# A change to a kernel

A Trainium2 kernel in raw Bass. Each change is traced through the code before it is run; then its result is given, and at the end why.

## The inputs

From the reference program:

~~~python
kernel_name = 'mk_dlrm_tower_d1_rec_r8_303dd6'
~~~

The reference program's inputs, by name, type and shape:

~~~text
dense_ctx: float32 [1024, 16]
ids: int32 [1024, 32]
tbl_0: float32 [12500, 64]
tbl_1: float32 [125000, 64]
tbl_2: float32 [1000, 64]
tbl_3: float32 [12500, 64]
tbl_4: float32 [12500, 64]
tbl_5: float32 [125000, 64]
tbl_6: float32 [12500, 64]
tbl_7: float32 [125000, 64]
tbl_8: float32 [1000, 64]
tbl_9: float32 [1000, 64]
tbl_10: float32 [1000, 64]
tbl_11: float32 [1000, 64]
tbl_12: float32 [1250, 64]
tbl_13: float32 [1000, 64]
tbl_14: float32 [1250, 64]
tbl_15: float32 [12500, 64]
tbl_16: float32 [1250, 64]
tbl_17: float32 [1000, 64]
tbl_18: float32 [12500, 64]
tbl_19: float32 [1250, 64]
tbl_20: float32 [12500, 64]
tbl_21: float32 [12500, 64]
tbl_22: float32 [1250, 64]
tbl_23: float32 [1000, 64]
tbl_24: float32 [1250, 64]
tbl_25: float32 [1250, 64]
tbl_26: float32 [1000, 64]
tbl_27: float32 [1000, 64]
tbl_28: float32 [1000, 64]
tbl_29: float32 [1000, 64]
tbl_30: float32 [1000, 64]
tbl_31: float32 [1000, 64]
W_top1: float32 [512, 512]
b_top1: float32 [512]
W_top2: float32 [512, 256]
b_top2: float32 [256]
W_top3: float32 [256, 1]
L0_rec_kernel: float32 [64, 496, 64]
~~~

## The kernel

This version passes the check below.

~~~python
from contextlib import ExitStack
import numpy as np
import concourse.bass as bass
from concourse import mybir
F32 = mybir.dt.float32
F32R = mybir.dt.float32r
I32 = mybir.dt.int32
ALU = mybir.AluOpType
ACT = mybir.ActivationFunctionType
AX_X = mybir.AxisListType.X
P = 128
FIELDS = 32
EMBED = 64
BATCH = 1024
DENSE = 16
HID1, HID2 = 512, 256
TILES = BATCH // P
PAIRS = FIELDS * (FIELDS - 1) // 2
BANK = 8
FULL = 2 * BANK
GROUP = 4
GROUPS = FIELDS // GROUP
AHEAD = 3
DSLOTS = AHEAD + 1
CHUNK = BANK
CHUNKS = PAIRS // CHUNK
KSLOTS = 4
USLOTS = 3
K_AHEAD = 3
def pair(j, i):
    return j * (j - 1) // 2 + i
def plan_blocks():
    groups = []
    for g in range(GROUPS):
        blocks = []
        for j in range(GROUP * g, GROUP * g + GROUP):
            if j == 0:
                continue
            if j > FULL:
                blocks += [[(j, 0, FULL)], [(j, FULL, j - FULL)]]
            elif blocks and sum(n for _, _, n in blocks[-1]) + j <= FULL:
                blocks[-1].append((j, 0, j))
            else:
                blocks.append([(j, 0, j)])
        groups.append(blocks)
    return groups
GROUP_BLOCKS = plan_blocks()
BLOCKS = [b for g in GROUP_BLOCKS for b in g]
NB = len(BLOCKS)
FIRST = [sum(len(b) for b in GROUP_BLOCKS[:g]) for g in range(GROUPS + 1)]
WIDTH = [sum(n for _, _, n in b) for b in BLOCKS]
START = [sum(WIDTH[:k]) for k in range(NB + 1)]
FULLS = [k for k in range(NB) if WIDTH[k] == FULL]
ON_ACT = set(FULLS[1:13])
NA = len(ON_ACT)
NV = NB - NA
A_INDEX = {k: n for n, k in enumerate(sorted(ON_ACT))}
V_INDEX = {k: n for n, k in enumerate(k for k in range(NB) if k not in ON_ACT)}
assert NB % USLOTS == 0 and NA % 2 == 0 and NV % 2 == 0
MLP_AT = {3: 0, 4: 1, 5: 2, 6: 3}
def chunks_for(k):
    return -(-START[min(k, NB - 1) + 1] // CHUNK)
def turn_block(g):
    return min(FIRST[g] + USLOTS, FIRST[g + 1]) - 1
def build(nc, ids, tables, k_pairs, dense, w1, b1, w2, b2, w3, ident, out):
    with ExitStack() as ctx:
        def sb(name, shape, dt=F32):
            return ctx.enter_context(nc.sbuf_tensor(name, shape, dt))
        def sem(name):
            return ctx.enter_context(nc.semaphore(name))
        k_split = sb("k_split", [P, PAIRS * EMBED], F32R)
        k_raw = sb("k_raw", [EMBED, KSLOTS, CHUNK * EMBED])
        emb = [sb(f"emb{u}", [P, FIELDS * EMBED]) for u in range(2)]
        split_t = sb("split_t", [P, 2, GROUP // 2, 2, P], F32R)
        twice_t = sb("twice_t", [P, DSLOTS, GROUP // 2, 2, 2, P], F32R)
        prod_v = sb("prod_v", [P, 2, FULL * EMBED])
        prod_a = sb("prod_a", [P, 2, FULL * EMBED])
        h0 = [sb(f"h0_{u}", [P, 512]) for u in range(2)]
        h0_t = sb("h0_t", [P, 4, P])
        h1_t = sb("h1_t", [P, 4, P])
        h2_t = sb("h2_t", [P, 2, P])
        y_row = sb("y_row", [1, P])
        w1_sb = sb("w1_sb", [P, 4, HID1])
        w2_sb = sb("w2_sb", [P, 4, HID2])
        w3_sb = sb("w3_sb", [P, 2])
        b1_sb = sb("b1_sb", [P, 4])
        b2_sb = sb("b2_sb", [P, 2])
        id_sb = sb("id_sb", [P, P])
        ids_all = sb("ids_all", [P, TILES, FIELDS], I32)
        ids_now = [sb(f"ids_now{u}", [P, FIELDS], I32) for u in range(2)]
        u_ps = [ctx.enter_context(nc.psum_tensor(f"u_ps{s}", [P, FULL * EMBED], F32)) for s in range(USLOTS)]
        t_ps = ctx.enter_context(nc.psum_tensor("t_ps", [P, 512], F32))[:, 0:GROUP // 2 * P].rearrange(
            "p (m b) -> p m b", b=P)
        mlp_ps = ctx.enter_context(nc.psum_tensor("mlp_ps", [P, 4, P], F32))
        ids_loaded = sem("ids_loaded")
        ids_copied = sem("ids_copied")
        id_loaded = sem("id_loaded")
        weights_loaded = sem("weights_loaded")
        dense_loaded = [sem(f"dense_loaded{u}") for u in range(2)]
        gathered = [[sem(f"gathered{u}_{g}") for g in range(GROUPS)] for u in range(2)]
        k_loaded = [sem(f"k_loaded{s}") for s in range(KSLOTS)]
        k_hi_done = sem("k_hi_done")
        k_lo_done = sem("k_lo_done")
        transposed = sem("transposed")
        hi_done = sem("hi_done")
        lo_done = sem("lo_done")
        doubled = [sem(f"doubled{s}") for s in range(DSLOTS)]
        u_ready = sem("u_ready")
        multiplied = sem("multiplied")
        summed_v = sem("summed_v")
        summed_a = sem("summed_a")
        mlp_mm = sem("mlp_mm")
        mlp_out = sem("mlp_out")
        stored = sem("stored")
        block = ctx.enter_context(nc.Block())
        @block.gpsimd
        def _(pool):
            pool.wait_ge(ids_loaded, 16)
            copies_register = pool.alloc_register("copies")
            def tile(t, u):
                copies = t + 1
                if not isinstance(t, int):
                    pool.reg_mov(copies_register, t + 1)
                    copies = pool.snap(copies_register)
                nc.gpsimd.tensor_copy(ids_now[u][:], ids_all[:, t, :]).then_inc(ids_copied, 1)
                pool.wait_ge(ids_loaded, 16)
                pool.wait_ge(ids_copied, copies)
                for f in range(FIELDS):
                    nc.gpsimd.indirect_dma_start(
                        emb[u][:, f * EMBED:(f + 1) * EMBED], None, tables[f],
                        bass.IndirectOffsetOnAxis(ap=ids_now[u][:, f:f + 1], axis=0),
                    ).then_inc(gathered[u][f // GROUP], 16)
            tile(0, 0)
            tile(1, 1)
            with pool.Fori(1, TILES // 2) as it:
                for u in range(2):
                    t = 2 * it + u
                    pool.wait_ge(multiplied, (t - 1) * NB)
                    tile(t, u)
        @block.sync
        def _(sp):
            sp.dma_start(ids_all[:], ids.rearrange("(t p) f -> p t f", p=P)).then_inc(ids_loaded, 16)
            sp.dma_start(id_sb[:], ident).then_inc(id_loaded, 16)
            def double(t, g):
                sp.wait_ge(lo_done, t * GROUPS + g + 1)
                for parity in range(2):
                    for half in range(2):
                        sp.dma_start(
                            twice_t[half * EMBED:(half + 1) * EMBED, g % DSLOTS, :, parity].bitcast(F32),
                            split_t[parity * EMBED:(parity + 1) * EMBED, g % 2].bitcast(F32),
                        ).then_inc(doubled[g % DSLOTS], 16)
            def load_dense(t, u):
                sp.dma_start(h0[u][:, PAIRS:], dense[bass.ts(t, P), :]).then_inc(dense_loaded[u], 16)
            def tile(t, u, last=False):
                for g in range(GROUPS):
                    if g + AHEAD < GROUPS:
                        double(t, g + AHEAD)
                    elif not last:
                        double(t + 1, g + AHEAD - GROUPS)
                    if g == 1:
                        load_dense(t, u)
            for g in range(AHEAD):
                double(0, g)
            sp.dma_start(w1_sb[:], w1.rearrange("(c p) n -> p c n", p=P)).then_inc(weights_loaded, 16)
            sp.dma_start(w2_sb[:], w2.rearrange("(c p) n -> p c n", p=P)).then_inc(weights_loaded, 16)
            sp.dma_start(w3_sb[:], w3).then_inc(weights_loaded, 16)
            sp.dma_start(b1_sb[:], b1).then_inc(weights_loaded, 16)
            sp.dma_start(b2_sb[:], b2).then_inc(weights_loaded, 16)
            tile(0, 0)
            with sp.Fori(1, TILES - 1, 2) as t1:
                for d in range(2):
                    tile(t1 + d, (1 + d) % 2)
            tile(TILES - 1, (TILES - 1) % 2, last=True)
            sp.wait_ge(stored, 16 * TILES)
        @block.scalar
        def _(act):
            act.sem_inc(mlp_out, 1)
            def load_k(c):
                act.dma_start(
                    k_raw[:, c % KSLOTS], k_pairs[:, c * CHUNK * EMBED:(c + 1) * CHUNK * EMBED],
                ).then_inc(k_loaded[c % KSLOTS], 16)
            k_next = [0]
            def round_k(upto):
                while k_next[0] < min(upto, CHUNKS):
                    c = k_next[0]
                    act.wait_ge(k_loaded[c % KSLOTS], 16 * (c // KSLOTS + 1))
                    nc.scalar.activation(
                        k_split[0:EMBED, c * CHUNK * EMBED:(c + 1) * CHUNK * EMBED], k_raw[:, c % KSLOTS], ACT.Copy,
                    ).then_inc(k_hi_done, 1)
                    if c >= 2 and c - 2 + KSLOTS < CHUNKS:
                        act.wait_ge(k_lo_done, c - 1)
                        load_k(c - 2 + KSLOTS)
                    k_next[0] += 1
            def round_group(t, g, reused=True):
                act.wait_ge(transposed, t * GROUPS + g + 1)
                if reused:
                    before = g - 2 if g >= 2 else g - 2 + GROUPS
                    turn = (t if g >= 2 else t - 1) * (GROUPS // DSLOTS) + before // DSLOTS
                    act.wait_ge(doubled[before % DSLOTS], 64 * (turn + 1))
                nc.scalar.activation(split_t[:, g % 2, :, 0], t_ps, ACT.Copy).then_inc(hi_done, 1)
            def sum_block(t, u, k):
                act.wait_ge(multiplied, t * NB + k + 1)
                s = A_INDEX[k] % 2
                for n in range(WIDTH[k]):
                    product = prod_a[:, s, n * EMBED:(n + 1) * EMBED]
                    last = nc.scalar.activation(product, product, ACT.Copy,
                                                accum_out=h0[u][:, START[k] + n:START[k] + n + 1])
                last.then_inc(summed_a, 1)
            def mlp_step(t, step):
                act.wait_ge(mlp_mm, 4 * t + step + 1)
                if step == 0:
                    last = nc.scalar.activation(h0_t[:], mlp_ps[:], ACT.Copy)
                elif step == 1:
                    for m in range(4):
                        last = nc.scalar.activation(h1_t[:, m], mlp_ps[:, m], ACT.Relu, bias=b1_sb[:, m:m + 1])
                elif step == 2:
                    for m in range(2):
                        last = nc.scalar.activation(h2_t[:, m], mlp_ps[:, m], ACT.Relu, bias=b2_sb[:, m:m + 1])
                else:
                    act.wait_ge(stored, 16 * t)
                    last = nc.scalar.activation(y_row[:], mlp_ps[0:1, 0], ACT.Copy)
                last.then_inc(mlp_out, 1)
                if step == 3:
                    act.wait_ge(mlp_out, 4 * t + 5)
                    act.dma_start(out[:, bass.ts(t, P)], y_row[:]).then_inc(stored, 16)
            def tile(t, u, first=False, last=False):
                for g in range(GROUPS):
                    if first:
                        round_k(chunks_for(FIRST[g] + K_AHEAD))
                    if not first and g in MLP_AT:
                        mlp_step(t - 1, MLP_AT[g])
                    for k in range(FIRST[g], FIRST[g + 1]):
                        if first:
                            round_k(chunks_for(k + K_AHEAD + 1))
                        if k in ON_ACT:
                            sum_block(t, u, k)
                        if k == turn_block(g):
                            if g + AHEAD < GROUPS:
                                round_group(t, g + AHEAD)
                            elif not last:
                                round_group(t + 1, g + AHEAD - GROUPS)
            for c in range(KSLOTS):
                load_k(c)
            round_k(chunks_for(0))
            for g in range(AHEAD):
                round_group(0, g, reused=g >= 2)
            act.wait_ge(weights_loaded, 80)
            tile(0, 0, first=True)
            with act.Fori(1, TILES - 1, 2) as t1:
                for d in range(2):
                    tile(t1 + d, (1 + d) % 2)
            tile(TILES - 1, (TILES - 1) % 2, last=True)
            for step in range(4):
                mlp_step(TILES - 1, step)
        @block.vector
        def _(dve):
            k_next = [0]
            def split_k(upto):
                while k_next[0] < min(upto, CHUNKS):
                    c = k_next[0]
                    cols = slice(c * CHUNK * EMBED, (c + 1) * CHUNK * EMBED)
                    dve.wait_ge(k_hi_done, c + 1)
                    nc.vector.tensor_tensor(k_split[EMBED:P, cols], k_raw[:, c % KSLOTS],
                                            k_split[0:EMBED, cols].bitcast(F32), ALU.subtract).then_inc(k_lo_done, 1)
                    k_next[0] += 1
            def split_group(t, g):
                dve.wait_ge(hi_done, t * GROUPS + g + 1)
                nc.vector.tensor_tensor(split_t[:, g % 2, :, 1], t_ps,
                                        split_t[:, g % 2, :, 0].bitcast(F32), ALU.subtract).then_inc(lo_done, 1)
            def multiply(t, u, k):
                dve.wait_ge(u_ready, t * NB + k + 1)
                if k in ON_ACT:
                    a = A_INDEX[k]
                    if a >= 2 or not isinstance(t, int) or t > 0:
                        dve.wait_ge(summed_a, t * NA + a - 1)
                    product = prod_a[:, a % 2]
                else:
                    v = V_INDEX[k]
                    if v >= 2 or not isinstance(t, int) or t > 0:
                        dve.wait_ge(summed_v, t * NV + v - 1)
                    product = prod_v[:, v % 2]
                at = 0
                for j, i, n in BLOCKS[k]:
                    cols = slice(at * EMBED, (at + n) * EMBED)
                    last = nc.vector.tensor_tensor(product[:, cols], u_ps[k % USLOTS][:, cols],
                                                   emb[u][:, i * EMBED:(i + n) * EMBED], ALU.mult)
                    at += n
                last.then_inc(multiplied, 1)
            def sum_block(t, u, k):
                dve.wait_ge(multiplied, t * NB + k + 1)
                product = prod_v[:, V_INDEX[k] % 2, 0:WIDTH[k] * EMBED]
                nc.vector.tensor_reduce(h0[u][:, START[k]:START[k] + WIDTH[k]],
                                        product.rearrange("p (n e) -> p n e", e=EMBED), AX_X, ALU.add,
                                        ).then_inc(summed_v, 1)
            def tile(t, u, first=False, last=False):
                pending = None
                for g in range(GROUPS):
                    for k in range(FIRST[g], FIRST[g + 1]):
                        if first:
                            split_k(chunks_for(k + K_AHEAD))
                        if k == FIRST[g + 1] - 1:
                            if g + AHEAD < GROUPS:
                                split_group(t, g + AHEAD)
                            elif not last:
                                split_group(t + 1, g + AHEAD - GROUPS)
                        multiply(t, u, k)
                        if pending is not None:
                            sum_block(t, u, pending)
                            pending = None
                        if k not in ON_ACT:
                            pending = k
                if pending is not None:
                    sum_block(t, u, pending)
            split_k(chunks_for(0))
            for g in range(AHEAD):
                split_group(0, g)
            tile(0, 0, first=True)
            with dve.Fori(1, TILES - 1, 2) as t1:
                for d in range(2):
                    tile(t1 + d, (1 + d) % 2)
            tile(TILES - 1, (TILES - 1) % 2, last=True)
        @block.tensor
        def _(pe):
            def transpose_group(t, g, u):
                turn = (t // 2 if isinstance(t, int) else (t - u) // 2) + 1
                pe.wait_ge(gathered[u][g], 16 * GROUP * turn)
                if g > 0 or not isinstance(t, int) or t > 0:
                    pe.wait_ge(lo_done, t * GROUPS + g)
                for m in range(GROUP // 2):
                    f = GROUP * g + 2 * m
                    last = nc.tensor.transpose(t_ps[:, m], emb[u][:, f * EMBED:(f + 2) * EMBED], id_sb[:])
                last.then_inc(transposed, 1)
            def block_u(t, k):
                if k >= USLOTS or not isinstance(t, int) or t > 0:
                    pe.wait_ge(multiplied, t * NB + k + 1 - USLOTS)
                at = 0
                for j, i, n in BLOCKS[k]:
                    slot = j // GROUP % DSLOTS
                    done = 0
                    while done < n:
                        m = min(n - done, BANK - (at + done) % BANK)
                        dst = u_ps[k % USLOTS][:, (at + done) * EMBED:(at + done + m) * EMBED]
                        src = k_split[:, (pair(j, i) + done) * EMBED:(pair(j, i) + done + m) * EMBED]
                        for part in range(2):
                            last = nc.tensor.matmul(dst, twice_t[:, slot, j % GROUP // 2, j % 2, part], src,
                                                    start=(part == 0), stop=(part == 1))
                        done += m
                    at += n
                last.then_inc(u_ready, 1)
            def mlp_step(t, u, step):
                pe.wait_ge(mlp_out, 4 * t + step + 1)
                if step == 0:
                    pe.wait_ge(summed_v, (t + 1) * NV)
                    pe.wait_ge(summed_a, (t + 1) * NA)
                    turn = (t // 2 if isinstance(t, int) else (t - u) // 2) + 1
                    pe.wait_ge(dense_loaded[u], 16 * turn)
                    for c in range(4):
                        last = nc.tensor.transpose(mlp_ps[:, c], h0[u][:, c * P:(c + 1) * P], id_sb[:])
                elif step == 1:
                    for m in range(4):
                        for c in range(4):
                            last = nc.tensor.matmul(mlp_ps[:, m], w1_sb[:, c, m * P:(m + 1) * P], h0_t[:, c],
                                                    start=(c == 0), stop=(c == 3))
                elif step == 2:
                    for m in range(2):
                        for c in range(4):
                            last = nc.tensor.matmul(mlp_ps[:, m], w2_sb[:, c, m * P:(m + 1) * P], h1_t[:, c],
                                                    start=(c == 0), stop=(c == 3))
                else:
                    for c in range(2):
                        last = nc.tensor.matmul(mlp_ps[0:1, 0], w3_sb[:, c:c + 1], h2_t[:, c],
                                                start=(c == 0), stop=(c == 1))
                last.then_inc(mlp_mm, 1)
            def tile(t, u, first=False, last=False):
                for g in range(GROUPS):
                    if not first and g in MLP_AT:
                        mlp_step(t - 1, 1 - u, MLP_AT[g])
                    pe.wait_ge(doubled[g % DSLOTS], 64 * (t * (GROUPS // DSLOTS) + g // DSLOTS + 1))
                    for k in range(FIRST[g], FIRST[g + 1]):
                        if first:
                            pe.wait_ge(k_lo_done, chunks_for(k))
                        block_u(t, k)
                        if k == turn_block(g):
                            if g + AHEAD < GROUPS:
                                transpose_group(t, g + AHEAD, u)
                            elif not last:
                                transpose_group(t + 1, g + AHEAD - GROUPS, 1 - u)
            pe.wait_ge(id_loaded, 16)
            for g in range(AHEAD):
                transpose_group(0, g, 0)
            pe.wait_ge(weights_loaded, 80)
            tile(0, 0, first=True)
            with pe.Fori(1, TILES - 1, 2) as t1:
                for d in range(2):
                    tile(t1 + d, (1 + d) % 2)
            tile(TILES - 1, (TILES - 1) % 2, last=True)
            for step in range(4):
                mlp_step(TILES - 1, (TILES - 1) % 2, step)
def by_partition(v):
    return np.ascontiguousarray(np.asarray(v).reshape(-1, P).T)
def kernel(**inputs):
    import concourse.bacc as bacc
    from concourse.bass_utils import run_bass_kernel_spmd
    order = [i * (2 * FIELDS - i - 1) // 2 + j - i - 1 for j in range(FIELDS) for i in range(j)]
    w1 = np.asarray(inputs["W_top1"])
    k = np.asarray(inputs["L0_rec_kernel"])
    arrays = {
        "ids": np.asarray(inputs["ids"]),
        "k_pairs": np.ascontiguousarray(k[:, order, :]).reshape(EMBED, PAIRS * EMBED),
        "dense": np.asarray(inputs["dense_ctx"]),
        "w1": np.concatenate([w1[:PAIRS][order], w1[PAIRS:]], axis=0),
        "b1": by_partition(inputs["b_top1"]),
        "w2": np.asarray(inputs["W_top2"]),
        "b2": by_partition(inputs["b_top2"]),
        "w3": by_partition(inputs["W_top3"]),
        "ident": np.eye(P, dtype=np.float32),
    }
    for f in range(FIELDS):
        arrays[f"tbl_{f}"] = np.asarray(inputs[f"tbl_{f}"])
    nc = bacc.Bacc("TRN2", target_bir_lowering=False, num_devices=1)
    ap = {n: nc.dram_tensor(n, a.shape, mybir.dt.from_np(a.dtype), kind="ExternalInput").ap()
          for n, a in arrays.items()}
    out = nc.dram_tensor("out", (1, BATCH), F32, kind="ExternalOutput").ap()
    build(nc, ap["ids"], [ap[f"tbl_{f}"] for f in range(FIELDS)], ap["k_pairs"], ap["dense"],
          ap["w1"], ap["b1"], ap["w2"], ap["b2"], ap["w3"], ap["ident"], out)
    r = run_bass_kernel_spmd(nc, [arrays], core_ids=[0])
    return r.results[0]["out"].reshape(BATCH, 1)
~~~

## The check

Each version is built for the chip and then run in the instruction-level simulator with its race detector on. The run must end, and the outputs must be finite and agree with the reference within bounds. A version can fail by a data race, a semaphore race, a deadlock, NaN or inf, wrong values, a read of memory that it has not written, or a refusal by the build. The simulator fills memory that was never written with NaN and refuses most reads of bytes that still belong to an earlier tile.

## Change 1, to the kernel above

~~~diff
--- before.py
+++ after.py
@@ -37,7 +37,8 @@
             if j == 0:
                 continue
             if j > FULL:
-                blocks += [[(j, 0, FULL)], [(j, FULL, j - FULL)]]
+                n = BANK if j - BANK <= FULL else FULL
+                blocks += [[(j, 0, n)], [(j, n, j - n)]]
             elif blocks and sum(n for _, _, n in blocks[-1]) + j <= FULL:
                 blocks[-1].append((j, 0, j))
             else:
@@ -50,13 +51,12 @@
 FIRST = [sum(len(b) for b in GROUP_BLOCKS[:g]) for g in range(GROUPS + 1)]
 WIDTH = [sum(n for _, _, n in b) for b in BLOCKS]
 START = [sum(WIDTH[:k]) for k in range(NB + 1)]
-FULLS = [k for k in range(NB) if WIDTH[k] == FULL]
-ON_ACT = set(FULLS[1:13])
-NA = len(ON_ACT)
-NV = NB - NA
-A_INDEX = {k: n for n, k in enumerate(sorted(ON_ACT))}
-V_INDEX = {k: n for n, k in enumerate(k for k in range(NB) if k not in ON_ACT)}
-assert NB % USLOTS == 0 and NA % 2 == 0 and NV % 2 == 0
+PSLOTS = 4
+ACT_SHARE = 0.40
+ON_ACT = [round(w * ACT_SHARE) for w in WIDTH]
+assert NB % USLOTS == 0 and 2 * NB % PSLOTS == 0
+def product_slot(u, k):
+    return (u * NB + k) % PSLOTS
 MLP_AT = {3: 0, 4: 1, 5: 2, 6: 3}
 def chunks_for(k):
     return -(-START[min(k, NB - 1) + 1] // CHUNK)
@@ -73,8 +73,7 @@
         emb = [sb(f"emb{u}", [P, FIELDS * EMBED]) for u in range(2)]
         split_t = sb("split_t", [P, 2, GROUP // 2, 2, P], F32R)
         twice_t = sb("twice_t", [P, DSLOTS, GROUP // 2, 2, 2, P], F32R)
-        prod_v = sb("prod_v", [P, 2, FULL * EMBED])
-        prod_a = sb("prod_a", [P, 2, FULL * EMBED])
+        prod = sb("prod", [P, PSLOTS, FULL * EMBED])
         h0 = [sb(f"h0_{u}", [P, 512]) for u in range(2)]
         h0_t = sb("h0_t", [P, 4, P])
         h1_t = sb("h1_t", [P, 4, P])
@@ -200,9 +199,8 @@
                 nc.scalar.activation(split_t[:, g % 2, :, 0], t_ps, ACT.Copy).then_inc(hi_done, 1)
             def sum_block(t, u, k):
                 act.wait_ge(multiplied, t * NB + k + 1)
-                s = A_INDEX[k] % 2
-                for n in range(WIDTH[k]):
-                    product = prod_a[:, s, n * EMBED:(n + 1) * EMBED]
+                for n in range(ON_ACT[k]):
+                    product = prod[:, product_slot(u, k), n * EMBED:(n + 1) * EMBED]
                     last = nc.scalar.activation(product, product, ACT.Copy,
                                                 accum_out=h0[u][:, START[k] + n:START[k] + n + 1])
                 last.then_inc(summed_a, 1)
@@ -232,13 +230,12 @@
                     for k in range(FIRST[g], FIRST[g + 1]):
                         if first:
                             round_k(chunks_for(k + K_AHEAD + 1))
-                        if k in ON_ACT:
-                            sum_block(t, u, k)
-                        if k == turn_block(g):
+                        if k == min(turn_block(g) + 1, FIRST[g + 1] - 1):
                             if g + AHEAD < GROUPS:
                                 round_group(t, g + AHEAD)
                             elif not last:
                                 round_group(t + 1, g + AHEAD - GROUPS)
+                        sum_block(t, u, k)
             for c in range(KSLOTS):
                 load_k(c)
             round_k(chunks_for(0))
@@ -269,16 +266,10 @@
                                         split_t[:, g % 2, :, 0].bitcast(F32), ALU.subtract).then_inc(lo_done, 1)
             def multiply(t, u, k):
                 dve.wait_ge(u_ready, t * NB + k + 1)
-                if k in ON_ACT:
-                    a = A_INDEX[k]
-                    if a >= 2 or not isinstance(t, int) or t > 0:
-                        dve.wait_ge(summed_a, t * NA + a - 1)
-                    product = prod_a[:, a % 2]
-                else:
-                    v = V_INDEX[k]
-                    if v >= 2 or not isinstance(t, int) or t > 0:
-                        dve.wait_ge(summed_v, t * NV + v - 1)
-                    product = prod_v[:, v % 2]
+                if k >= PSLOTS or not isinstance(t, int) or t > 0:
+                    dve.wait_ge(summed_a, t * NB + k + 1 - PSLOTS)
+                    dve.wait_ge(summed_v, t * NB + k + 1 - PSLOTS)
+                product = prod[:, product_slot(u, k)]
                 at = 0
                 for j, i, n in BLOCKS[k]:
                     cols = slice(at * EMBED, (at + n) * EMBED)
@@ -288,12 +279,11 @@
                 last.then_inc(multiplied, 1)
             def sum_block(t, u, k):
                 dve.wait_ge(multiplied, t * NB + k + 1)
-                product = prod_v[:, V_INDEX[k] % 2, 0:WIDTH[k] * EMBED]
-                nc.vector.tensor_reduce(h0[u][:, START[k]:START[k] + WIDTH[k]],
+                product = prod[:, product_slot(u, k), ON_ACT[k] * EMBED:WIDTH[k] * EMBED]
+                nc.vector.tensor_reduce(h0[u][:, START[k] + ON_ACT[k]:START[k + 1]],
                                         product.rearrange("p (n e) -> p n e", e=EMBED), AX_X, ALU.add,
                                         ).then_inc(summed_v, 1)
             def tile(t, u, first=False, last=False):
-                pending = None
                 for g in range(GROUPS):
                     for k in range(FIRST[g], FIRST[g + 1]):
                         if first:
@@ -304,13 +294,9 @@
                             elif not last:
                                 split_group(t + 1, g + AHEAD - GROUPS)
                         multiply(t, u, k)
-                        if pending is not None:
-                            sum_block(t, u, pending)
-                            pending = None
-                        if k not in ON_ACT:
-                            pending = k
-                if pending is not None:
-                    sum_block(t, u, pending)
+                        if k > 0:
+                            sum_block(t, u, k - 1)
+                sum_block(t, u, NB - 1)
             split_k(chunks_for(0))
             for g in range(AHEAD):
                 split_group(0, g)
@@ -350,8 +336,8 @@
             def mlp_step(t, u, step):
                 pe.wait_ge(mlp_out, 4 * t + step + 1)
                 if step == 0:
-                    pe.wait_ge(summed_v, (t + 1) * NV)
-                    pe.wait_ge(summed_a, (t + 1) * NA)
+                    pe.wait_ge(summed_v, (t + 1) * NB)
+                    pe.wait_ge(summed_a, (t + 1) * NB)
                     turn = (t // 2 if isinstance(t, int) else (t - u) // 2) + 1
                     pe.wait_ge(dense_loaded[u], 16 * turn)
                     for c in range(4):
~~~

### Trace

1. The hunks in order.
- `plan_blocks`: j > 16 splits as 8 + (j-8) when that fits, otherwise 16 + (j-16). It touches WIDTH, START, u_ps columns and the k chunks.
- Constants: ON_ACT becomes a list of pairs per block for ScalarE. PSLOTS=4 and `product_slot` are new; A_INDEX, V_INDEX, NA and NV go.
- Buffers: `prod` with 4 slots replaces `prod_v` and `prod_a`.
- Scalar `sum_block` sums the first ON_ACT[k] pairs of every block.
- Scalar `tile`: `round_group` moves to min(turn+1, last block), before that block's sum.
- Vector `multiply`: waits on both summed semaphores at block k-4.
- Vector `sum_block` and `tile`: every block's rest is summed one block late, and the pending logic goes.
- PE `mlp_step`: waits summed_v and summed_a at (t+1)*NB.

2. Block plan by hand.
- g0: 6. g1: 15, 7. g2: 8, 9, 10, 11. g3: 12, 13, 14, 15.
- g4: 16, then 8,9, 8,10, 8,11. g5: 8,12, 8,13, 8,14, 8,15.
- g6: 8,16 (24-8=16 fits), then 16,9, 16,10, 16,11. g7: 16,12, 16,13, 16,14, 16,15.
- Counts are 1+2+4+4+7+8+8+8 = 42, so NB=42, 42%3=0 and 84%4=0. The asserts hold.
- FIRST is 0,1,3,7,11,18,26,34,42, and START[42]=496. No width exceeds 16, so u_ps (two banks) holds each block, and `BANK - (at + done) % BANK` keeps each matmul in one bank. Each start/stop pair closes before the next start in that bank, so clearing the bits there loses no partial sum.

3. Is `last` always bound, and is either share empty? round(0.4w) gives 6→2, 7→3, 8→3, 9→4, 10→4, 11→4, 12→5, 13→5, 14→6, 15→6, 16→6. Both shares are at least 1. ScalarE writes h0 columns START+n for n < ON_ACT; VectorE writes START+ON_ACT to START[k+1]. They are disjoint and together cover 0..495. The dense DMA fills 496..511.

4. Does the slot agree with the running block number? (t*42+k)%4 = (2t+k)%4, and `product_slot` gives (42u+k)%4 = (2u+k)%4 with u = t%2. They are equal for every t. Size: 4*16*64*4 = 16384 bytes, the same as the two old buffers together.

5. Slot reuse. Multiply of block N = t*42+k writes the slot of N-4. It waits `summed_a` and `summed_v` at N+1-4, which counts sums through block N-4. Tile 0, k=4: both ≥ 1. Tile 1, k=0: both ≥ 39, block 38, slot 2, and product_slot(1,0)=42%4=2. Tile 7, k=41: both ≥ 332. Each semaphore rises by one from one engine only, so no other increment can meet a wait. ScalarE's increment sits on the last activation of its strict FIFO.

6. Both engines use one slot at once: is that a race? ScalarE rewrites columns 0..ON_ACT*64 in place, while VectorE reads ON_ACT*64 up to WIDTH*64. There is no common byte. Each waits `multiplied` at t*NB+k+1 first, and VectorE's own read after write is covered by that wait too.

7. Can VectorE wait on itself? At block k it has issued sums through k-2, and multiply needs k-4. In the next tile `sum_block(t, u, NB - 1)` has already been issued. No self-wait is unmet.

8. The moved `round_group`. turn_block is 0,2,5,9,13,20,28,36; the ScalarE places are 0,2,6,10,14,21,29,37.
- VectorE waits hi_done before multiply of the group's last block L, with multiplies through L-1 issued. ScalarE must finish sums through place-1 ≤ L-1, which needs only multiplied through L-1. Had the call come after the sum in g0 or g1 it would have needed multiply(L); the diff puts `sum_block` last, so it does not.
- `transposed` needs PE past block turn ≤ L, hence multiplied through turn-3, already available. PE's lo_done for the preceding group was given one group earlier. For g=3: VectorE at k=10 waits hi_done 8t+7, ScalarE has summed 9, PE transposes after block 9 with lo_done 8t+6 from k=6. It proceeds.
- ScalarE also waits doubled for group g+1; SP issues it after that group's split, done two groups back or more. A later DMA on the same doubled semaphore needs a later split that follows this round, so no early count arises.

9. First tile, the k pipeline. ScalarE at block k rounds to chunks_for(k+4); chunk c waits k_lo_done ≥ c-1, so chunk c-2 must be split. The largest is chunks_for(k+4)-3. VectorE at block k splits up to chunks_for(k+3) before multiplying. That suffices if two successive ceilings differ by at most 2, and a width ≤ 16 gives this. Start: chunks_for(0)=1, chunks_for(3)=ceil(36/8)=5; ScalarE's c=4 waits k_lo_done 3, while VectorE at k=0 splits up to 5. VectorE at block k needs hi through chunks_for(k+3), which ScalarE gives at block k-1 before its sum; that needs multiplied k-2 only. PE at block k needs chunks_for(k) and holds for multiplied k-3, so VectorE reaches k-2 and has split chunks_for(k+1). There is no cycle.

10. The MLP steps. PE at g=3 of tile t waits summed_v and summed_a ≥ 42t. VectorE finishes its part at the end of tile t-1 with no wait on tile t; ScalarE sums block 41 before tile t. ScalarE's step 0 waits mlp_mm after sums through block 6, while PE needs multiplied only through 3 to get there. The later steps at g=4, 5, 6 follow the same form. Tile 7's final steps need 336 on both, and 8*42=336 arrives.

11. h0[u] reuse. Tile t writes h0[u] after multiply(t,0), which waits u_ready 42t+1. PE issued that after the transpose of h0[u] for tile t-2 (tile t-1, g=3), and matmuls complete in program order. ScalarE follows through `multiplied`. The dense load follows lo_done 8t+5, whose split comes after multiply(t,1). All ordered.

12. emb reuse. `multiplied` ≥ (t-1)*42 before the gathers covers all of tile t-2. NB in that wait is still 42, and `multiplied` still rises once per block. Multiply reads fields below j, and PE has waited gathered for those groups before u_ready.

13. Operand rules. VectorE multiply takes one PSUM and one SBUF input; the reduce reads SBUF with a contiguous inner 64; ScalarE accumulates into fp32 SBUF. PSUM banks are 6+1+1 = 8. PE writes one u_ps slot while VectorE reads another, guarded by multiplied at k-3.

14. Weighing. No fault was found. The riskiest new access is the shared `prod` slot, rewritten by VectorE after two readers; it is closed by `dve.wait_ge(summed_a, t * NB + k + 1 - PSLOTS)` and its summed_v twin. The riskiest ordering, the moved round, is closed by the `min(...)` place and the sum after it. The forecast is that the version passes.

Verdict before the run: it passes the check (chance of passing: 92 in 100).

### Result

The version passed the check.

## Why change 1 passed

A near version deadlocked:

~~~text
DeadlockException: Deadlock detected!
simulate(): machine quiescent with 25 timeline(s) still parked — deadlock:
  core 0 I-2373: parked on SemWait { wait: SyncWait { sync_type: semaphore, id: 129, ant_name: Some("hi_done"), wait_mode: sem_ge_imm, wait_value: Some(4), wait_reg: None }, receive_overhead_ns: 7 }
  core 0 I-3835: parked on SemWait { wait: SyncWait { sync_type: semaphore, id: 130, ant_name: Some("lo_done"), wait_mode: sem_ge_imm, wait_value: Some(4), wait_reg: None }, receive_overhead_ns: 29 }
[cut]
~~~

From that version to this one:

~~~diff
--- before.py
+++ after.py
@@ -231,10 +231,10 @@
                         if first:
                             round_k(chunks_for(k + K_AHEAD + 1))
-                        sum_block(t, u, k)
-                        if k == turn_block(g):
+                        if k == min(turn_block(g) + 1, FIRST[g + 1] - 1):
                             if g + AHEAD < GROUPS:
                                 round_group(t, g + AHEAD)
                             elif not last:
                                 round_group(t + 1, g + AHEAD - GROUPS)
+                        sum_block(t, u, k)
             for c in range(KSLOTS):
                 load_k(c)
~~~

The easiest place to break is the ring between ScalarE and VectorE in groups whose turn block is also their last block: g=0 (block 0) and g=1 (block 2).

VectorE calls `split_group(t, g + AHEAD)` before `multiply(t, u, k)` at the last block. At block 0 of tile 0 it therefore waits for `hi_done` 4. ScalarE gives that fourth increment in `round_group(0, 3)`.

The near version ran `sum_block(t, u, k)` first. Its wait for `multiplied` 1 needs the multiply that stands behind VectorE's wait. The message shows `hi_done` parked at value 4, likely VectorE's `split_group(0, 3)`. It also shows `lo_done` at 4, likely SP's `double(0, 3)` or PE's `transpose_group(0, 4)`, either of which would be waiting downstream.

The passing version rounds at `min(turn_block(g) + 1, FIRST[g + 1] - 1)` and puts `sum_block` after it, so ScalarE needs only multiplies before the last block.

The original kernel also summed before rounding. It was safe because blocks 0 and 2 have widths 6 and 7, while `ON_ACT` held only blocks of width 16. Change 1 gives every block a ScalarE share.

The rule comes from the code: each engine's waits stand in its program order, and an increment placed behind a wait cannot release that wait.

The trace in hindsight. The forecast was right. Step 8 decided it: it states that with the call after the sum, g0 and g1 "would have needed multiply(L)", which is the near version's deadlock, and closes it by the new order. The pass also agrees with the closures of the shared `prod` slot in steps 4 to 6 and of the first-tile chunk pipeline in step 9: the simulator found no race and no hang there. Behaviour on a chip is not run.

To carry over. When a change makes an engine wait at blocks where it had no work before, check for each group whether an increment it issues after that wait is needed by the other engine before that same block; test first the groups whose turn block is also their last block.
